# A change to a kernel

A Trainium2 kernel in raw Bass. Each change is traced through the code before it is run; then its result is given, and at the end why.

## The inputs

From the reference program:

~~~python
kernel_name = 'mk_seq_postln_d2_jaxref_r4_ad9d0a'
~~~

The reference program's inputs, by name, type and shape:

~~~text
L0_attn_x: float32 [2, 2048, 256]
L0_attn_ln1_g: float32 [256]
L0_attn_ln1_b: float32 [256]
L0_attn_in_proj_w: float32 [256, 1024]
L0_attn_conv_w: float32 [512, 1, 4]
L0_attn_conv_b: float32 [512]
L0_attn_x_proj_w: float32 [512, 32]
L0_attn_dt_proj_w: float32 [16, 512]
L0_attn_dt_proj_b: float32 [512]
L0_attn_A_log: float32 [512, 16]
L0_attn_D_skip: float32 [512]
L0_attn_out_proj_w: float32 [512, 256]
L0_attn_ln2_g: float32 [256]
L0_attn_ln2_b: float32 [256]
L0_attn_q_w: float32 [256, 256]
L0_attn_k_w: float32 [256, 64]
L0_attn_v_w: float32 [256, 64]
L0_attn_o_w: float32 [256, 256]
L0_attn_ln3_g: float32 [256]
L0_attn_ln3_b: float32 [256]
L0_attn_w1: float32 [256, 1024]
L0_attn_w2: float32 [1024, 256]
L0_attn_w3: float32 [256, 1024]
L0_ffn_centroids: float32 [8, 256]
L0_ffn_ln_g: float32 [256]
L0_ffn_ln_b: float32 [256]
L0_ffn_w1: float32 [8, 256, 1024]
L0_ffn_b1: float32 [8, 1024]
L0_ffn_w2: float32 [8, 1024, 256]
L0_ffn_b2: float32 [8, 256]
L1_attn_alpha: float32 []
L1_attn_Wq: float32 [256, 256]
L1_attn_bq: float32 [256]
L1_attn_Wk: float32 [256, 256]
L1_attn_bk: float32 [256]
L1_attn_Wv: float32 [256, 256]
L1_attn_bv: float32 [256]
L1_attn_W_o: float32 [16, 16, 16]
L1_attn_Wfc: float32 [256, 256]
L1_attn_bfc: float32 [256]
L1_ffn_w1: float32 [256, 1024]
L1_ffn_b1: float32 [1024]
L1_ffn_w2: float32 [1024, 256]
L1_ffn_b2: float32 [256]
~~~

## The kernel

This version passes the check below. Parts that the changes do not touch are left out, as marked.

~~~python
# ... lines 1 to 3 stand in the diff
from concourse import mybir
F32 = mybir.dt.float32
BF16 = mybir.dt.bfloat16
I32 = mybir.dt.int32
U32 = mybir.dt.uint32
ALU = mybir.AluOpType
ACT = mybir.ActivationFunctionType
AX = mybir.AxisListType
P = 128
B, L, D = 2, 2048, 256
T = B * L
NT = T // P
TPB = L // P
KD = D // P
CH = 512
TPC = CH // P
NC = T // CH
EPS = 1e-5
DI, DS, DC = 512, 16, 4
ND = DI // P
H, DH = 16, 16
KV = 4
PAIRS = ((0, 0), (0, 1), (0, 2), (1, 0), (1, 1), (2, 0))
KS = len(PAIRS) * DH
KM = KS + 3
MASKED = -1e30
FF = 1024
NF = FF // P
E = 8
CAP = T // E
WA_COLS, WB_COLS = 6144, 8192
class Chain:
    def __init__(self, eng, sem):
        self.eng, self.sem, self.n = eng, sem, 0
    def restart(self):
        self.eng.sem_clear(self.sem)
        self.n = 0
    def post(self, ins):
        ins.then_inc(self.sem, 1)
        self.n += 1
    def join(self):
        self.eng.wait_ge(self.sem, self.n)
    def __call__(self, ins):
        self.post(ins)
        self.join()
class Core:
    def __init__(self, nc, ctx, args, out):
        self.nc, self.ctx, self.a, self.out = nc, ctx, args, out
        sb = self.sb(ctx)
        self.X = sb("X", [P, NT, D], F32)
        self.WA = sb("WA", [P, WA_COLS], F32)
        self.WB = sb("WB", [P, WB_COLS], F32)
        self.ident = sb("ident", [P, P], F32)
        self.identb = sb("identb", [P, P], BF16)
        self.stats = sb("stats", [P, NT, 6], F32)
        self.mean = sb("mean", [P, NT], F32)
        self.rstd = sb("rstd", [P, NT], F32)
        self.lnt = sb("lnt", [P, 3, NT], F32)
        self.slots = sb("slots", [P, NT], U32)
        self.sorted = nc.dram_tensor("sorted", (T, D), F32, kind="Internal").ap()
        self.hidden = nc.dram_tensor("hidden", (T, D), F32, kind="Internal").ap()
        self.PS = ctx.enter_context(nc.psum_tensor("PS", [P, 8, CH], F32))
        self.chain_v = nc.alloc_semaphore("chain_v")
        self.chain_a = nc.alloc_semaphore("chain_a")
        self.first_sem = self.chain_a.num + 1
        self.stage_sems = []
        self.pool_sems = 0
    def sb(self, ctx):
        return lambda name, shape, dt: ctx.enter_context(self.nc.sbuf_tensor(name, shape, dt))
    def sem(self, name):
        self.stage_sems.append(
            self.nc.alloc_semaphore(name, num=self.first_sem + len(self.stage_sems)))
        return self.stage_sems[-1]
    def pool_dma_sem(self, name):
        self.pool_sems += 1
        return self.nc.alloc_semaphore(name, num=256 - self.pool_sems)
    def end_stage(self):
        if not self.stage_sems:
            return
        end = self.first_sem + len(self.stage_sems)
# ... lines 84 to 87 left out
    def sems(self, stage, names):
        return [self.sem(f"{stage}_{n}") for n in names.split()]
def each_tile(eng, body, n=NT):
# ... lines 91 to 93 left out
def row_stats(dve, k, tile, rows=None):
    return dve.bn_stats(k.stats[:, tile, :], k.X[:, tile, :] if rows is None else rows)
def tiles_of(first, n):
    return slice(first, first + n) if isinstance(first, int) else bass.ds(first, n)
def variances(dve, k, chain, var_ready, first=0, n=NT):
    tiles = tiles_of(first, n)
# ... lines 100 to 109 left out
def inverse_roots(dve, k, chain, std_ready, turn, first=0, n=NT):
    dve.wait_ge(std_ready, turn)
    chain(dve.reciprocal(k.rstd[:, tiles_of(first, n)], k.lnt[:, 0, 0:n]))
def finish_norm_dve(dve, k, chain, var_ready, std_ready, turn=1, first=0, n=NT):
    variances(dve, k, chain, var_ready, first, n)
    inverse_roots(dve, k, chain, std_ready, turn, first, n)
def finish_norm_act(act, k, var_ready, std_ready, turn=1, n=NT):
    act.wait_ge(var_ready, turn)
    act.activation(k.lnt[:, 0, 0:n], k.lnt[:, 2, 0:n], ACT.Sqrt).then_inc(std_ready, 1)
def normalised(dve, k, out, tile, rows=None):
    rows = k.X[:, tile, :] if rows is None else rows
# ... lines 121 to 128 left out
MB = ND // HALF
CYCLE = HALF * DS
SLOTS = NC * CYCLE
RING, BRING = 4, 4
def w_uses():
    order = []
    for c in range(-2, NC + 1):
        for kind, q, n in (("conv", c + 1, ND), ("out", c - 1, TPC // 2), ("bc", c + 1, 1),
                           ("turn", c + 2, KD), ("dt", c + 1, ND), ("xs", c + 2, ND),
                           ("gp", c + 2, ND)):
# ... lines 139 to 142 left out
    return sum(1 for i in range(g + 1) if i // CYCLE % (NC // B) != NC // B - 1)
def stage_mamba(k):
    nc, a, X, PS = k.nc, k.a, k.X, k.PS
    with ExitStack() as ctx:
        sb = k.sb(ctx)
# ... lines 148 to 152 left out
        hh = k.WB[:, 0:4096].rearrange("p (u m n) -> p u m n", u=RING, m=MB)
        hC = k.WB[:, 4096:6144].rearrange("p (u m n) -> p u m n", u=2, m=MB)
        Bs = k.WB[:, 6144:8192].rearrange("p (u n) -> p u n", u=BRING)
        gb = sb("m_gb", [P, 2, KD], F32)
# ... lines 157 to 161 left out
        negmean = sb("m_negmean", [P, NT], F32)
# ... lines 163 to 170 left out
        hn = sb("m_hn", [P, TPC, D], F32)
        hT = sb("m_hT", [P, KD, CH], F32)
# ... lines 173 to 188 left out
        use = w_uses()
        def bank(kind, q, m=0):
            return PS[:, 5 + use[kind, q, m] % 3, :]
        def full(eng, kind, q, m=0):
            eng.wait_ge(w_full, use[kind, q, m] + 1)
        def freed(kind, q, m=0):
# ... lines 195 to 477 left out
                def claim(kind, q, m=0):
                    i = use[kind, q, m]
                    if i >= 3:
                        pe.wait_ge(w_free[i % 3], i // 3)
# ... lines 482 to 500 left out
                def project(kind, q, m):
                    claim(kind, q, m)
                    i = m + (ND if kind == "gp" else 0)
                    for kd in range(KD):
                        mm = pe.matmul(bank(kind, q, m), in_w[:, kd, P * i:P * i + P],
                                       hT[:, kd, :], start=(kd == 0), stop=(kd == KD - 1))
                    mm.then_inc(w_full, 1)
# ... lines 508 to 589 left out
NHP = H // 2
QB = 4
NJ = TPB // QB
NS = 2 * B
NQ = NS * NJ * 2
QRING, ORING = 4, 3
REACH = 60
SIDE = P // 2
assert REACH <= SIDE
def causal_windows():
    scores = [[(i, CH * c, min(CH, P * (i + 1) - CH * c), P * i - CH * c, P * (c == J), 0)
               for i in range(QB * J, QB * J + QB) for c in range(J + 1)] for J in range(NJ)]
    turned = [[(j, max(P * j - CH * J, 0), CH - max(P * j - CH * J, 0), P * (j >= QB * J), 0)
               for j in [*range(QB * J, QB * J + QB), *range(QB * J)]] for J in range(NJ)]
    return scores, turned
def band_windows():
    scores, turned = [], []
    for J in range(NJ):
# ... lines 608 to 616 left out
def block_of(q):
    return q // (2 * NJ), q // 2 % NJ, q % 2
RUNS = ((0, 3, 0), (48, 2, 1), (80, 1, 2))
class Plan:
    def __init__(self, causal):
        scores, turned = causal_windows() if causal else band_windows()
        per = 1 if causal else 2
        rate, lead, build_lead, step = (4.2, 5, 5, 0.5) if causal else (2.0, 6, 6, 0.7)
        told, multiplied, projected, gap = (3, 6, 7, 0.7) if causal else (4.5, 8.5, 10, 0.9)
        span, apart = (12, (6, 18)) if causal else (9, (5, 10))
        self.windows, self.first = [], []
# ... lines 628 to 631 left out
        acts = []
        for n, (q, _) in enumerate(self.windows):
            acts += [(n, "turn", n, 0), (n + 0.25, "turn", n, 1), (n + 1.45, "pv", n)]
        maxima = [(q, hh, w) for q in range(NQ) for w in scores[block_of(q)[1]]
                  for hh in range(0, 4, per)]
        at, when, ended, began, reached = float("inf"), [], {}, {}, {}
        for q, hh, w in reversed(maxima):
# ... lines 639 to 646 left out
        self.last_max = {q: m for m, (q, _, _) in enumerate(maxima)}
        uses = []
# ... lines 649 to 657 left out
        need = []
# ... lines 659 to 662 left out
        end = float("inf")
        parts = ("q0", "r0", "q1", "r1", "k", "v") if causal else ("q0", "q1", "k0", "k1", "v0", "v1")
        prepared = []
# ... lines 666 to 669 left out
        for b, c, begin in reversed(prepared):
            for i, kind in enumerate(("t0", "t1") + parts):
                uses.append((begin + i * span / 8, kind, b, c))
        taken, placed = [], []
        for kind, way in (("rows", 1), ("out", 1), (None, -1)):
# ... lines 675 to 685 left out
        self.use, self.item, self.source, ready = {}, {}, [], {}
# ... lines 687 to 710 left out
        self.order = [a[1:] for a in sorted(acts, key=lambda a: a[0])]
        self.items = len(self.item)
def stage_attention(k, causal):
    nc, a, X, PS = k.nc, k.a, k.X, k.PS
    nk = KV // 2 if causal else NHP
    tag = "g" if causal else "w"
    plan = Plan(causal)
    order, wins, first, use = plan.order, plan.windows, plan.first, plan.use
    per = 1 if causal else 2
    KRING = 2 * NJ if causal else NJ
    slots = 3 if causal else 4
    wide = max(w[2] for _, w in wins)
    columns = NJ if causal else 1
    pre = "L0_attn_" if causal else "L1_attn_"
    with ExitStack() as ctx:
        sb = k.sb(ctx)
        QT = k.WB[0:KM, :].bitcast(BF16).rearrange("p (u h n) -> p u h n", u=QRING, h=NHP)
        o_w = k.WA[:, 0:4 * D].rearrange("p (g n) -> p g n", g=4)
        at = 4 * D
        q_w = k.WA[:, at:at + KD * D].rearrange("p (c n) -> p c n", c=KD)
# ... lines 731 to 776 left out
        KT = sb(tag + "_KT", [KM, KRING, nk, CH], BF16)
        hT = sb(tag + "_hT", [P, 2, KD, CH], F32)
        raw = sb(tag + "_raw", [P, slots, CH], F32)
        parts = sb(tag + "_parts", [P, slots, 3, CH], BF16)
        pT = sb(tag + "_pT", [P, 2, 4, wide], F32)
        Ot, rden, On = (sb(tag + n, [P, ORING, CH], F32) for n in ("_Ot", "_rden", "_On"))
        mxp = sb(tag + "_mxp", [P, 6, QB, 4, columns], F32)
        negm = sb(tag + "_negm", [P, 2, QB * 4], F32)
        mparts = sb(tag + "_mparts", [P, 2, 3, QB * 4], BF16)
        rowst = sb(tag + "_rowst", [3 * QB * 4, 2, P], BF16)
        d16 = sb(tag + "_d16", [P, ORING, QB * 4], F32)
        r16 = sb(tag + "_r16", [P, ORING, QB * 4], F32)
        def dram(name, shape, dt):
            return nc.dram_tensor(tag + name, shape, dt, kind="Internal").ap()
# ... lines 791 to 797 left out
        dn = dram("_dn", (4, 2, 4, CH), F32)
        dm = dram("_dm", (2, 3 * QB * 4, P), BF16)
        dc = dram("_dc", (2 * DH, L), F32)
# ... lines 801 to 809 left out
        stored = [k.sem(f"{tag}_stored{i}") for i in range(slots)]
        built = [k.sem(f"{tag}_built{i}") for i in range(QRING)]
        rows_st, rows_in, den_st, den_in, inv_st, inv_in = (
            [k.sem(f"{tag}_{n}{i}") for i in range(2)]
            for n in ("rows_st", "rows_in", "den_st", "den_in", "inv_st", "inv_in"))
# ... lines 815 to 819 left out
        def chunk(q):
            s, J, g = block_of(q)
            return NJ * s + J
        def region(s, c):
            return (NJ * s + c) % KRING
        def full(eng, *key):
            eng.wait_ge(w_full, use[key] + 1)
        def item(*key):
            return plan.item[key]
        def place(it, j):
            return 2 - j if not causal and plan.source[it][0][0] == "k" else j
        def item_rows(it):
            return 64 if causal and plan.source[it][0] == "k" else P
        def claim_raw(eng, it):
            if it >= slots:
                eng.wait_ge(cast2, it - slots + 1)
        def out_tiles(q, r):
            s, J, g = block_of(q)
            t = TPB * (s // 2) + QB * J + 2 * r
            return slice(t, t + 2)
        with nc.Block() as block:
            @block.sync
            def _(sp):
                def load(dst, src, **kw):
                    sp.dma_start(dst, src, **kw).then_inc(w_in, 16)
                    n_in[0] += 1
                def weight(dst, name):
                    load(dst, a[pre + name].rearrange("(c p) n -> p c n", p=P))
# ... lines 848 to 1335 left out
            def _(pe):
# ... lines 1337 to 1369 left out
                def claim(*key):
                    if use[key]:
                        pe.wait_ge(w_free, use[key])
                def project(dst, w, lo, n, side):
                    for kd in range(KD):
                        mm = pe.matmul(dst, w[:, kd, lo:lo + n], hT[:, side, kd, :], start=(kd == 0),
                                       stop=(kd == KD - 1))
                    return mm
                for what, *x in order:
                    if what == "max":
# ... lines 1380 to 1402 left out
                        mm.then_inc(mx, 1)
                    elif what == "turn":
# ... lines 1405 to 1407 left out
                        if n == first[q] and pair == 0:
                            pe.wait_ge(rows_in[q % 2], 16 * (q // 2 + 1))
                        if n:
                            pe.wait_ge(ex, 2 * n + pair - 1)
                        for h2 in range(2):
                            h = 4 * g + 2 * pair + h2
                            bank = PS[:, 2 * pair + h2, :]
# ... lines 1415 to 1423 left out
                        mm.then_inc(st, 1)
                    elif what == "pv":
                        n, = x
                        q, (j, at, width, _, _) = wins[n]
                        s, J, g = block_of(q)
                        opens, closes = n == first[q], n + 1 == first[q + 1]
                        pe.wait_ge(ex, 2 * n + 2)
                        if opens and q:
                            pe.wait_ge(o_out, q)
# ... lines 1433 to 1437 left out
                        mm.then_inc(pv, 1)
                    elif what == "use":
# ... lines 1440 to 1447 left out
                        elif kind == "out":
                            _, q, r = x
                            s, J, g = block_of(q)
                            pe.wait_ge(normed, q + 1)
                            for t in range(2):
                                i = 2 * r + t
                                mm = pe.matmul(PS[:, 7, D * t:D * t + D],
                                               On[:, q % ORING, P * i:P * i + P],
                                               o_w[:, 2 * (s % 2) + g, :], start=(t == 0),
                                               stop=(t == 1), skip_group_check=True)
                        elif kind in ("t0", "t1"):
                            _, b, c = x
                            kd = int(kind[1])
                            for j in range(QB):
                                t = TPB * b + QB * c + j
                                if causal:
                                    pe.wait_ge(hn_ready, QB * (NJ * b + c) + j + 1)
                                src = hn[:, j, :] if causal else X[:, t, :]
                                mm = pe.transpose(PS[:, 7, P * j:P * j + P],
                                                  src[:, P * kd:P * kd + P], k.ident[:, :])
                        elif kind[0] in "qrk":
                            w = {"q": q_w, "r": r_w if causal else None, "k": k_w}[kind[0]]
                            mm = project(PS[:, 7, :], w, P * int(kind[1:] or 0), P, x[2] % 2)
                        else:
                            tiles = range(QB) if causal else range(2 * int(kind[1]),
                                                                   2 * int(kind[1]) + 2)
                            n = 64 if causal else D
                            for i, t in enumerate(tiles):
                                for kd in range(KD):
                                    mm = pe.matmul(PS[:, 7, n * i:n * i + n],
                                                   hT[:, x[2] % 2, kd, P * t:P * t + P],
                                                   v_w[:, kd, :],
# ... lines 1480 to 1487 stand in the diff
    nc, a, X, PS = k.nc, k.a, k.X, k.PS
    swiglu, expert, gelu = (kind == x for x in ("swiglu", "expert", "gelu"))
    tag = "f" if gelu else kind[0]
    with ExitStack() as ctx:
        sb = k.sb(ctx)
        def weights(arena, at, c):
            return arena[:, at:at + 2048].rearrange("p (c n) -> p c n", c=c)
        if swiglu:
            w1, w3, w2 = [weights(k.WA, 0, KD)] * 2, weights(k.WA, 2048, KD), \
                [weights(k.WA, 4096, NF)] * 2
        elif expert:
            w1, w2 = ([weights(k.WB, 4096 * u + at, c) for u in range(2)]
                      for at, c in ((0, KD), (2048, NF)))
        else:
            w1, w2 = [weights(k.WB, 0, KD)] * 2, [weights(k.WB, 2048, NF)] * 2
        if not swiglu:
            nb = E if expert else 1
            b1r = sb(tag + "_b1r", [nb * NF, P], F32)
# ... lines 1506 to 1509 left out
        if not gelu:
            gb = sb(tag + "_gb", [P, 2, KD], F32)
        if not gelu:
            hn = sb(tag + "_hn", [P, 2, TPC, D], F32)
        hT = sb(tag + "_hT", [P, 2, KD, CH], F32)
# ... lines 1515 to 1517 left out
        (w_in, b_in, b2_in, b_T, ones_set, hn_ready, hnT, hT_ready, up, silu, G_ready, down, x_sum, x_out,
         var_ready, std_ready, renorm, freed, combined, stat) = k.sems(
            tag, "w_in b_in b2_in b_T ones hn_ready hnT hT_ready up silu G_ready down x_sum x_out "
            "var std renorm freed combined stat")
        w_e, rows_in = ([k.sem(f"{tag}_{n}{u}") for u in range(2)] for n in ("w_e", "rows"))
        stored = k.pool_dma_sem(tag + "_stored") if expert else k.sem(tag + "_stored")
# ... lines 1524 to 1529 left out
        with nc.Block() as block:
            @block.sync
            def _(sp):
# ... lines 1533 to 1543 left out
                if expert:
# ... lines 1545 to 1550 left out
                    rows = k.sorted.rearrange("(c j p) d -> c p j d", p=P, j=TPC)
                    with sp.Fori(0, NC // 2) as it:
                        for u in range(2):
# ... lines 1554 to 1557 left out
                            sp.dma_start(hn[:, u, :, :], rows[c]).then_inc(rows_in[u], 16)
                if gelu:
                    sp.dma_start(b1r[:, :], a["L1_ffn_b1"].rearrange("(f p) -> f p", p=P))\
                        .then_inc(b_in, 16)
                    sp.dma_start(b2[:, 0, :], a["L1_ffn_b2"].rearrange("(one d) -> one d", one=1)
                                 .broadcast_to([P, D])).then_inc(b2_in, 16)
                    o = k.out.rearrange("(c j p) d -> c p j d", p=P, j=TPC)
                    sp.sem_inc(freed, 2)
# ... lines 1566 to 1759 left out
                def transpose(c, it, u):
                    if expert:
                        pe.wait_ge(rows_in[u], 16 * it + 16)
                    elif swiglu:
                        pe.wait_ge(hn_ready, TPC * c + TPC)
                    for kd in range(KD):
                        for j in range(TPC):
                            src = X[:, TPC * c + j, :] if gelu else hn[:, u, j, :]
                            mm = pe.transpose(PS[:, 4 + kd, P * j:P * j + P],
                                              src[:, P * kd:P * kd + P], k.ident[:, :])
                        mm.then_inc(hnT, 1)
# ... lines 1771 to 2341 left out
def kernel(**inputs):
# ... lines 2343 to 2346 left out
    for name, value in {**inputs, **constants()}.items():
# ... lines 2348 to 2350 left out
        args[name] = nc.dram_tensor(f"in_{name}", v.shape, mybir.dt.from_np(v.dtype),
# ... lines 2352 to 2356 left out
~~~

## The check

Each version is built for the chip and then run in the instruction-level simulator with its race detector on. The run must end, and the outputs must be finite and agree with the reference within bounds. A version can fail by a data race, a semaphore race, a deadlock, NaN or inf, wrong values, a read of memory that it has not written, or a refusal by the build. The simulator fills memory that was never written with NaN and refuses most reads of bytes that still belong to an earlier tile.

## Change 1, to the kernel above

~~~diff
--- before.py
+++ after.py
@@ -1,3 +1,4 @@
+import math
 from contextlib import ExitStack
 import numpy as np
 import concourse.bass as bass
@@ -1480,8 +1481,573 @@
                                                    start=(i == 0 and kd == 0),
                                                    stop=(kd == KD - 1), skip_group_check=True)
                         mm.then_inc(w_full, 1)
+MAX_BANKS = (4, 5, 7)
+KQ = DH + 1
+class CausalPlan:
+    def __init__(self):
+        scores, turned = causal_windows()
+        lead, build_lead, step, rate = 5, 6, 0.6, 1.06
+        told, multiplied, projected, gap = 4.5, 9, 10.5, 0.7
+        span, apart = 12, (6, 18)
+        self.windows, self.first = [], []
+        for q in range(NQ):
+            self.first.append(len(self.windows))
+            self.windows += [(q, w) for w in turned[block_of(q)[1]]]
+        self.first.append(len(self.windows))
+        acts = []
+        for n in range(len(self.windows)):
+            acts += [(n, "turn", n, 0), (n + 0.25, "turn", n, 1), (n + 1.45, "pv", n)]
+        maxima = [(q, w) for q in range(NQ) for w in scores[block_of(q)[1]]]
+        at, when, ended, began = float("inf"), [], {}, {}
+        for q, w in reversed(maxima):
+            at = min(at, self.first[q] - lead)
+            ended.setdefault(q, at)
+            at -= 1 / rate
+            began[q] = math.floor(at) - 0.02
+            when.append(math.floor(at))
+        when.reverse()
+        self.last_max = {}
+        for m, ((q, w), n) in enumerate(zip(maxima, when)):
+            early, late = (0.6, 0.65) if m and when[m - 1] == n else (-0.01, 0.24)
+            acts += [(n + early, "max", 2 * m, q, 2, w), (n + late, "max", 2 * m + 1, q, 0, w)]
+            self.last_max[q] = 2 * m + 1
+        uses = []
+        for q in range(NQ):
+            closed = self.first[q + 1] + 0.45
+            uses.append((ended[q] + 1.0, "rows", q))
+            uses += [(closed + projected + 1.2 * gap * r, "out", q, r) for r in range(2)]
+            acts += [(ended[q] + 0.1, "parts", q), (closed + 0.2, "den", q),
+                     (closed + told / 2, "den_in", q), (closed + told, "inv", q),
+                     (closed + told + 0.1, "inv_out", q),
+                     (closed + (told + multiplied) / 2 - 0.2, "inv_in", q),
+                     (closed + multiplied, "mul", q)]
+        need = []
+        for u in range(NS * NJ):
+            need.append(began[2 * u])
+            acts.append((need[u] - build_lead, "build", u))
+        end = float("inf")
+        prepared = []
+        for b in reversed(range(B)):
+            for c in reversed(range(NJ)):
+                end = min(need[2 * NJ * b + c] - build_lead - 5 * step - 1, end - apart[b])
+                prepared.append((b, c, end - span))
+        for b, c, begin in reversed(prepared):
+            for i, kind in enumerate(("t0", "t1", "q0", "r0", "q1", "r1", "k", "v")):
+                uses.append((begin + i * span / 8, kind, b, c))
+        taken, placed = [], []
+        for kind, way in (("rows", 1), ("out", 1), (None, -1)):
+            chosen = [x for x in uses if x[1] == kind or kind is None and
+                      x[1] not in ("rows", "out")]
+            limit = None
+            for p, *key in sorted(chosen, key=lambda x: way * x[0]):
+                p = p if limit is None else way * max(way * p, way * limit)
+                for y in sorted(taken, key=lambda y: way * y):
+                    if abs(y - p) < gap - 1e-9:
+                        p = y + way * gap
+                limit = p
+                taken.append(p)
+                placed.append((p, *key))
+        self.use, self.item, self.source, ready = {}, {}, [], {}
+        for i, (at, *key) in enumerate(sorted(placed)):
+            self.use[tuple(key)] = i
+            acts.append((at, "use", *key))
+            kind = key[0]
+            if kind == "out" and key[2] and key[1] % 2 and block_of(key[1])[0] % 2:
+                acts.append((at + 1.0, "stats", key[1]))
+            if kind == "rows":
+                acts.append((at + 2 * step, "rows_in", *key[1:]))
+            if kind == "t0":
+                acts.append((at - 4 * step, "hn", *key[1:]))
+            if kind in ("r0", "r1", "k"):
+                it = len(self.item)
+                self.item[("q" + kind[1] if kind[0] == "r" else kind, *key[1:])] = it
+                self.source.append(tuple(key))
+                acts += [(at + step, "sum", it), (at + step * 3, "store", it, *key)]
+                ready[key[1], key[2]] = at + step * 3
+            if kind == "v":
+                acts.append((at + 2 * step, "store_v", *key[1:]))
+        for u, p in enumerate(need):
+            assert ready[u // (2 * NJ), u % NJ] < p - build_lead
+        self.order = [a[1:] for a in sorted(acts, key=lambda a: a[0])]
+        self.ring, i = {}, 0
+        for what, *x in self.order:
+            if what == "max":
+                self.ring["max", x[0]] = i
+                i += 2
+            elif what == "use":
+                self.ring[tuple(x)] = i
+                i += 1
 def stage_causal_attention(k):
-    stage_attention(k, True)
+    nc, a, X, PS = k.nc, k.a, k.X, k.PS
+    nk = KV // 2
+    plan = CausalPlan()
+    order, wins, first, use, ring = plan.order, plan.windows, plan.first, plan.use, plan.ring
+    KRING = 2 * NJ
+    slots = 3
+    pre = "L0_attn_"
+    with ExitStack() as ctx:
+        sb = k.sb(ctx)
+        KT = k.WB[:, :].rearrange("p (u g n) -> p u g n", u=KRING, g=nk)
+        o_w = k.WA[:, 0:4 * D].rearrange("p (g n) -> p g n", g=4)
+        at = 4 * D
+        q_w = k.WA[:, at:at + KD * D].rearrange("p (c n) -> p c n", c=KD)
+        at += KD * D
+        r_w = k.WA[:, at:at + KD * D].rearrange("p (c n) -> p c n", c=KD)
+        at += KD * D
+        k_w = k.WA[:, at:at + KD * P].rearrange("p (c n) -> p c n", c=KD)
+        at += KD * P
+        v_w = k.WA[:, at:at + KD * 64].rearrange("p (c n) -> p c n", c=KD)
+        at += KD * 64
+        V = k.WA[:, at:at + KRING * QB * nk * 32].rearrange(
+            "p (u t h d) -> p u t h d", u=KRING, t=QB, h=nk)
+        cs = sb("g_cs", [P, 2, L], F32)
+        rope = sb("g_rope", [P, TPB, 2, DH], F32)
+        gb = sb("g_gb", [P, 2, KD], F32)
+        negmean = sb("g_negmean", [P, NT], F32)
+        hn = sb("g_hn", [P, QB, D], F32)
+        turned_by = sb("g_tb", [P, slots, CH], F32)
+        mask_q = sb("g_mq", [P, CH], BF16)
+        mask_k = sb("g_mk", [P, P], BF16)
+        Vst = sb("g_Vst", [P, QB, 2 * nk, 32], F32)
+        QT = sb("g_QT", [P, QRING, nk, CH], F32)
+        hT = sb("g_hT", [P, 2, KD, CH], F32)
+        raw = sb("g_raw", [P, slots, CH], F32)
+        pT = sb("g_pT", [P, 2, 4, CH], F32)
+        Ot, rden, On = (sb("g" + n, [P, ORING, CH], F32) for n in ("_Ot", "_rden", "_On"))
+        mxp = sb("g_mxp", [P, 6, QB, 4, NJ], F32)
+        negm = sb("g_negm", [P, 2, QB * 4], F32)
+        rowst = sb("g_rowst", [QB * 4, 2, P], F32)
+        d16 = sb("g_d16", [P, ORING, QB * 4], F32)
+        r16 = sb("g_r16", [P, ORING, QB * 4], F32)
+        def dram(name, shape):
+            return nc.dram_tensor("g" + name, shape, F32, kind="Internal").ap()
+        dq = dram("_dq", (B, 2, NJ, P, CH))
+        dk = dram("_dk", (B, NJ, KV * DH, CH))
+        dv = dram("_dv", (B, NJ, P, QB, 2 * nk, 32))
+        dn = dram("_dn", (4, 2, 4, CH))
+        dm = dram("_dm", (2, QB * 4, P))
+        dc = dram("_dc", (2 * DH, L))
+        (w_in, zeroed, swapped, norm_ready, rope_mm, rope_out, rope_st, cs_in, ones_set, v_set,
+         hn_ready, w_full, summed, v_stored, mx, m_red, st, ex, pv, o_out, inv_done, normed,
+         x_out, var_ready, std_ready) = k.sems(
+            "g", "w_in zeroed swapped norm_ready rope_mm rope_out rope_st cs_in ones_set v_set "
+            "hn_ready w_full summed v_stored mx m_red st ex pv o_out inv_done normed "
+            "x_out var std")
+        bank_free = [k.sem(f"g_bank_free{i}") for i in range(3)]
+        stored = [k.sem(f"g_stored{i}") for i in range(slots)]
+        built = [k.sem(f"g_built{i}") for i in range(QRING)]
+        rows_st, rows_in, den_st, den_in, inv_st, inv_in = (
+            [k.sem(f"g_{n}{i}") for i in range(2)]
+            for n in ("rows_st", "rows_in", "den_st", "den_in", "inv_st", "inv_in"))
+        N_BUILD = 4 + 4 + 1
+        n_in = [0]
+        def chunk(q):
+            s, J, g = block_of(q)
+            return NJ * s + J
+        def region(s, c):
+            return (NJ * s + c) % KRING
+        def rows_of(hh, n):
+            return slice(32 * hh, 32 * hh + n)
+        def bank(i):
+            return PS[:, MAX_BANKS[i % 3], :]
+        def full(eng, *key):
+            eng.wait_ge(w_full, use[key] + 1)
+        def emptied(eng, *key):
+            i = ring[key]
+            eng.wait_ge(bank_free[i % 3], i // 3 + 1)
+        def item(*key):
+            return plan.item[key]
+        def item_rows(it):
+            return 64 if plan.source[it][0] == "k" else P
+        def claim_raw(eng, it):
+            if it >= slots:
+                eng.wait_ge(stored[it % slots], 16 * (it // slots))
+        def out_tiles(q, r):
+            s, J, g = block_of(q)
+            t = TPB * (s // 2) + QB * J + 2 * r
+            return slice(t, t + 2)
+        with nc.Block() as block:
+            @block.sync
+            def _(sp):
+                def load(dst, src, **kw):
+                    sp.dma_start(dst, src, **kw).then_inc(w_in, 16)
+                    n_in[0] += 1
+                def weight(dst, name):
+                    load(dst, a[pre + name].rearrange("(c p) n -> p c n", p=P))
+                load(rope[:, :, :, :], a["c_rope"])
+                for i, name in enumerate(("ln2_g", "ln2_b")):
+                    load(gb[:, i, :], a[pre + name].rearrange("(c p) -> p c", p=P),
+                         allow_slow_non_contiguous=True)
+                weight(q_w, "q_w")
+                weight(k_w[:, :, 0:64], "k_w")
+                weight(v_w, "v_w")
+                load(mask_q[:, CH - P:CH], a["c_mask_q"])
+                load(mask_k[:, :], a["c_mask_k"])
+                sp.wait_ge(zeroed, 1)
+                wo = a[pre + "o_w"].rearrange("(g h d) n -> h d g n", h=4, d=DH)
+                for h in range(4):
+                    load(o_w[rows_of(h, DH), :, :], wo[h])
+                sp.wait_ge(rope_out, NJ)
+                sp.dma_start(dc, pT[0:2 * DH, 0, :, :].rearrange("p c n -> p (c n)"))\
+                    .then_inc(rope_st, 16)
+                sp.wait_ge(rope_st, 16)
+                for i in range(2):
+                    for h in range(NHP):
+                        sp.dma_start(cs[DH * h:DH * h + DH, i, :], dc[DH * i:DH * i + DH, :])\
+                            .then_inc(cs_in, 16)
+                sp.wait_ge(ones_set, 1)
+                for what, *x in order:
+                    if what == "store":
+                        it, kind, b, c = x
+                        sp.wait_ge(summed, it + 1)
+                        dst = dk[b, c] if kind[0] == "k" else dq[b, int(kind[1]), c]
+                        sp.dma_start(dst, raw[0:item_rows(it), it % slots, :])\
+                            .then_inc(stored[it % slots], 16)
+                    elif what == "store_v":
+                        b, c = x
+                        emptied(sp, "v", b, c)
+                        sp.dma_start(dv[b, c], Vst[:, :, :, :]).then_inc(v_stored, 16)
+                    elif what == "build":
+                        u, = x
+                        s, c = u // NJ, u % NJ
+                        b, half = s // 2, s % 2
+                        for kind in (f"q{half}", "k"):
+                            it = item(kind, b, c)
+                            sp.wait_ge(stored[it % slots], 16 * (it // slots + 1))
+                        sp.wait_ge(v_stored, 16 * (NJ * b + c + 1))
+                        if u >= QRING:
+                            sp.wait_ge(pv, first[2 * (u - QRING) + 2])
+                        q_src = dq[b, half, c].rearrange("(g h d) t -> h d g t", h=4, d=DH)
+                        k_src = dk[b, c, nk * DH * half:nk * DH * half + nk * DH, :]\
+                            .rearrange("(g d) t -> d g t", d=DH)
+                        for h in range(4):
+                            sp.dma_start(QT[rows_of(h, DH), u % QRING, :, :], q_src[h])\
+                                .then_inc(built[u % QRING], 16)
+                            sp.dma_start(KT[rows_of(h, DH), region(s, c), :, :], k_src)\
+                                .then_inc(built[u % QRING], 16)
+                        sp.dma_start(V[:, region(s, c), :, :, :],
+                                     dv[b, c, :, :, nk * half:nk * half + nk, :])\
+                            .then_inc(built[u % QRING], 16)
+                    elif what == "use" and x[0] == "rows":
+                        q = x[1]
+                        emptied(sp, "rows", q)
+                        if q >= 2:
+                            sp.wait_ge(rows_in[q % 2], 16 * (q // 2))
+                        sp.dma_start(dm[q % 2], rowst[:, q % 2, :]).then_inc(rows_st[q % 2], 16)
+                    elif what == "rows_in":
+                        q, = x
+                        s, J, g = block_of(q)
+                        sp.wait_ge(rows_st[q % 2], 16 * (q // 2 + 1))
+                        sp.dma_start(QT[DH:P:32, chunk(q) % QRING, g, :],
+                                     dm[q % 2].rearrange("(h i) t -> h (i t)", h=4))\
+                            .then_inc(rows_in[q % 2], 16)
+                    elif what == "den":
+                        q, = x
+                        sp.wait_ge(o_out, q + 1)
+                        if q >= 2:
+                            sp.wait_ge(normed, q - 1)
+                        sp.dma_start(dn[q % 4, 0], Ot[DH:P:32, q % ORING, :])\
+                            .then_inc(den_st[q % 2], 16)
+                    elif what == "den_in":
+                        q, = x
+                        sp.wait_ge(den_st[q % 2], 16 * (q // 2 + 1))
+                        sp.dma_start(d16[:, q % ORING, :],
+                                     dn[q % 4, 0].rearrange("h (i e) -> (h i) e", e=QB * 4))\
+                            .then_inc(den_in[q % 2], 16)
+                    elif what == "inv_out":
+                        q, = x
+                        sp.wait_ge(inv_done, q + 1)
+                        sp.dma_start(dn[q % 4, 1].rearrange("h (i e) -> (h i) e", e=QB * 4),
+                                     r16[:, q % ORING, :]).then_inc(inv_st[q % 2], 16)
+                    elif what == "inv_in":
+                        q, = x
+                        sp.wait_ge(inv_st[q % 2], 16 * (q // 2 + 1))
+                        for h in range(4):
+                            sp.dma_start(rden[rows_of(h, 32), q % ORING, :],
+                                         dn[q % 4, 1, h].unsqueeze(0).broadcast_to([32, CH]))\
+                                .then_inc(inv_in[q % 2], 16)
+            N_IN = n_in[0]
+            @block.gpsimd
+            def _(pool):
+                pool.memset(o_w, 0.0).then_inc(zeroed, 1)
+                pool.memset(KT, 1.0).then_inc(ones_set, 1)
+                pool.wait_ge(w_in, 16 * N_IN)
+                for j in range(2):
+                    to, of = (slice(DH // 2 * i, DH // 2 * i + DH // 2) for i in (j, 1 - j))
+                    for kd in range(KD):
+                        q_in, q_out = (w[:, kd, :].rearrange("p (h d) -> p h d", d=DH)
+                                       for w in (q_w, r_w))
+                        pool.tensor_copy(q_out[:, :, to], q_in[:, :, of])
+                        k_in, k_out = (k_w[:, kd, n:n + 64].rearrange("p (h d) -> p h d", d=DH)
+                                       for n in (0, 64))
+                        pool.tensor_copy(k_out[:, :, to], k_in[:, :, of]).then_inc(swapped, 1)
+                pool.wait_ge(norm_ready, 1)
+                for what, *x in order:
+                    if what == "hn":
+                        b, c = x
+                        i = NJ * b + c
+                        if i:
+                            full(pool, "t1", (i - 1) // NJ, (i - 1) % NJ)
+                        for j in range(QB):
+                            t = TPB * b + QB * c + j
+                            pool.tensor_scalar(hn[:, j, :], X[:, t, :], negmean[:, t:t + 1],
+                                               k.rstd[:, t:t + 1], ALU.add, ALU.mult)\
+                                .then_inc(hn_ready, 1)
+                    elif what == "sum":
+                        it, = x
+                        n = item_rows(it)
+                        emptied(pool, *plan.source[it])
+                        now = raw[0:n, it % slots, :]
+                        pool.tensor_tensor(now, now, turned_by[0:n, it % slots, :], ALU.add)\
+                            .then_inc(summed, 1)
+                    elif what == "mul":
+                        q, = x
+                        pool.wait_ge(inv_in[q % 2], 64 * (q // 2 + 1))
+                        if q >= ORING:
+                            full(pool, "out", q - ORING, 1)
+                        pool.tensor_tensor(On[:, q % ORING, :], Ot[:, q % ORING, :],
+                                           rden[:, q % ORING, :], ALU.mult).then_inc(normed, 1)
+            @block.scalar
+            def _(act):
+                finish_norm_act(act, k, var_ready, std_ready)
+                for c in range(NJ):
+                    act.wait_ge(rope_mm, c + 1)
+                    act.activation(pT[0:2 * DH, 0, c, :], PS[0:2 * DH, c, :], ACT.Copy)\
+                        .then_inc(rope_out, 1)
+                act.wait_ge(rope_st, 16)
+                act.wait_ge(w_in, 16 * N_IN)
+                act.wait_ge(v_set, 2)
+                act.preload_act_table(ACT.Exp)
+                for what, *x in order:
+                    if what == "turn":
+                        n, pair = x
+                        q, (j, at, width, _, _) = wins[n]
+                        act.wait_ge(st, 2 * n + pair + 1)
+                        if pair == 0 and n >= 2:
+                            act.wait_ge(pv, n - 1)
+                        act.activation(pT[:, n % 2, 2 * pair:2 * pair + 2, 0:width],
+                                       PS[:, 2 * pair:2 * pair + 2, at:at + width],
+                                       ACT.Exp, scale=DH ** -0.5).then_inc(ex, 1)
+                    elif what == "pv":
+                        n, = x
+                        q = wins[n][0]
+                        if n + 1 == first[q + 1]:
+                            act.wait_ge(pv, n + 1)
+                            if q >= ORING:
+                                act.wait_ge(normed, q - ORING + 1)
+                            act.activation(Ot[:, q % ORING, :], PS[:, 6, :], ACT.Copy)\
+                                .then_inc(o_out, 1)
+                    elif what == "use" and x[0] == "rows":
+                        q, i = x[1], ring[tuple(x)]
+                        full(act, "rows", q)
+                        if q >= 2:
+                            act.wait_ge(rows_st[q % 2], 16 * (q // 2))
+                        act.activation(rowst[:, q % 2, :], bank(i)[0:QB * 4, 0:P], ACT.Copy)\
+                            .then_inc(bank_free[i % 3], 1)
+                    elif what == "use" and x[0] in ("t0", "t1"):
+                        kd, side, i = int(x[0][1]), x[2] % 2, ring[tuple(x)]
+                        full(act, *x)
+                        act.activation(hT[:, side, kd, :], bank(i), ACT.Identity,
+                                       scale=gb[:, 0, kd:kd + 1], bias=gb[:, 1, kd:kd + 1])\
+                            .then_inc(bank_free[i % 3], 1)
+                    elif what == "use" and x[0] == "v":
+                        _, b, c = x
+                        i = ring[tuple(x)]
+                        full(act, *x)
+                        if b or c:
+                            act.wait_ge(v_stored, 16 * (NJ * b + c))
+                        act.activation(Vst[:, :, :, 0:DH],
+                                       bank(i)[:, 0:QB * 64].rearrange("p (t h d) -> p t h d",
+                                                                       t=QB, d=DH), ACT.Copy)\
+                            .then_inc(bank_free[i % 3], 1)
+            @block.vector
+            def _(dve):
+                chain = Chain(dve, k.chain_v)
+                chain.restart()
+                finish_norm_dve(dve, k, chain, var_ready, std_ready)
+                chain(dve.tensor_scalar(negmean[:, :], k.mean[:, :], -1.0, None, ALU.mult))
+                dve.sem_inc(norm_ready, 1)
+                chain(dve.memset(mask_q[:, 0:CH - P], 0.0))
+                dve.memset(Vst[:, :, :, :], 0.0).then_inc(v_set, 1)
+                dve.wait_ge(v_set, 1)
+                dve.memset(Vst[:, :, :, DH:DH + 1], 1.0).then_inc(v_set, 1)
+                dve.wait_ge(w_in, 16 * N_IN)
+                dve.wait_ge(cs_in, 16 * 2 * NHP)
+                for what, *x in order:
+                    if what == "max":
+                        m, q, hh, (i, k0, width, m0, m_width, m_at) = x
+                        for e in range(2):
+                            r = ring["max", m] + e
+                            dve.wait_ge(mx, 2 * m + e + 1)
+                            scores = bank(r)[:, 0:width]
+                            to = mxp[:, q % 6, i % QB, hh + e, k0 // CH:k0 // CH + 1]
+                            if m_width:
+                                ins = dve.tensor_tensor_reduce(
+                                    out=scores, in0=scores, in1=mask_q[:, CH - width:CH],
+                                    scale=1.0, scalar=-3e38, op0=ALU.add, op1=ALU.max,
+                                    accum_out=to)
+                            else:
+                                ins = dve.tensor_reduce(to, scores, AX.X, ALU.max)
+                            ins.then_inc(bank_free[r % 3], 1)
+                    elif what == "parts":
+                        q, = x
+                        J = block_of(q)[1]
+                        end = ring["max", plan.last_max[q]] + 2
+                        for r in range(end - 3, end):
+                            dve.wait_ge(bank_free[r % 3], r // 3 + 1)
+                        if q >= 2:
+                            full(dve, "rows", q - 2)
+                        dve.tensor_reduce(
+                            negm[:, q % 2, :].rearrange("p (h i) -> p h i", h=4),
+                            mxp[:, q % 6, :, :, 0:J + 1].rearrange("p i h c -> p h i c"),
+                            AX.X, ALU.max, negate=True).then_inc(m_red, 1)
+                    elif what == "inv":
+                        q, = x
+                        dve.wait_ge(den_in[q % 2], 16 * (q // 2 + 1))
+                        dve.reciprocal(r16[:, q % ORING, :], d16[:, q % ORING, :])\
+                            .then_inc(inv_done, 1)
+                    elif what == "use" and x[0] == "out":
+                        _, q, r = x
+                        i, tiles = ring[tuple(x)], out_tiles(q, r)
+                        full(dve, *x)
+                        dve.tensor_tensor(X[:, tiles, :], X[:, tiles, :],
+                                          bank(i).rearrange("p (t d) -> p t d", t=2), ALU.add)\
+                            .then_inc(bank_free[i % 3], 1)
+                    elif what == "stats":
+                        q, = x
+                        s, J, g = block_of(q)
+                        for r in range(2):
+                            emptied(dve, "out", q, r)
+                        for t in range(TPB * (s // 2) + QB * J, TPB * (s // 2) + QB * J + QB):
+                            row_stats(dve, k, t).then_inc(x_out, 1)
+                    elif what == "use" and x[0] in ("q0", "r0", "q1", "r1"):
+                        _, b, c = x
+                        it, i = item("q" + x[0][1], b, c), ring[tuple(x)]
+                        full(dve, *x)
+                        rot = int(x[0][0] == "r")
+                        if not rot:
+                            claim_raw(dve, it)
+                        to = turned_by if rot else raw
+                        dve.tensor_tensor(to[:, it % slots, :], bank(i),
+                                          cs[:, rot, CH * c:CH * c + CH], ALU.mult)\
+                            .then_inc(bank_free[i % 3], 1)
+                    elif what == "use" and x[0] == "k":
+                        _, b, c = x
+                        it, i = item(*x), ring[tuple(x)]
+                        full(dve, *x)
+                        claim_raw(dve, it)
+                        for rot, to in ((0, raw), (1, turned_by)):
+                            rows = slice(64 * rot, 64 * rot + 64)
+                            ins = dve.tensor_tensor(to[0:64, it % slots, :], bank(i)[rows, :],
+                                                    cs[rows, rot, CH * c:CH * c + CH], ALU.mult)
+                        ins.then_inc(bank_free[i % 3], 1)
+            @block.tensor
+            def _(pe):
+                pe.wait_ge(w_in, 16 * N_IN)
+                for c in range(NJ):
+                    for i in range(QB):
+                        t = QB * c + i
+                        mm = pe.transpose(PS[0:2 * DH, c, P * i:P * i + P],
+                                          rope[:, t, :, :].rearrange("p a d -> p (a d)"),
+                                          k.ident[:, :])
+                    mm.then_inc(rope_mm, 1)
+                pe.wait_ge(swapped, 2 * KD)
+                pe.wait_ge(rope_out, NJ)
+                def claim(i):
+                    if i >= 3:
+                        pe.wait_ge(bank_free[i % 3], i // 3)
+                def project(dst, w, lo, n, side):
+                    for kd in range(KD):
+                        mm = pe.matmul(dst, w[:, kd, lo:lo + n], hT[:, side, kd, :], start=(kd == 0),
+                                       stop=(kd == KD - 1))
+                    return mm
+                for what, *x in order:
+                    if what == "max":
+                        m, q, hh, (i, k0, width, *_) = x
+                        s, J, g = block_of(q)
+                        u = chunk(q)
+                        if plan.last_max.get(q - 1, -1) + 1 == m:
+                            pe.wait_ge(built[u % QRING], 16 * N_BUILD * (u // QRING + 1))
+                        for e in range(2):
+                            claim(ring["max", m] + e)
+                        for e in range(2):
+                            rows = rows_of(hh + e, DH)
+                            pe.matmul(bank(ring["max", m] + e)[:, 0:width],
+                                      QT[rows, u % QRING, g, P * (i % QB):P * (i % QB) + P],
+                                      KT[rows, region(s, k0 // CH), g, 0:width],
+                                      start=True, stop=True).then_inc(mx, 1)
+                    elif what == "turn":
+                        n, pair = x
+                        q, (j, at, width, m_width, m_at) = wins[n]
+                        s, J, g = block_of(q)
+                        if n == first[q] and pair == 0:
+                            pe.wait_ge(rows_in[q % 2], 16 * (q // 2 + 1))
+                        if n:
+                            pe.wait_ge(ex, 2 * n + pair - 1)
+                        for hh in (2 * pair, 2 * pair + 1):
+                            rows = rows_of(hh, KQ)
+                            mm = pe.matmul(PS[:, hh, at:at + width],
+                                           KT[rows, region(s, j // QB), g,
+                                              P * (j % QB):P * (j % QB) + P],
+                                           QT[rows, chunk(q) % QRING, g, at:at + width],
+                                           start=True, stop=not m_width)
+                        if m_width:
+                            for hh in (2 * pair, 2 * pair + 1):
+                                mm = pe.matmul(PS[:, hh, at:at + m_width], k.identb[:, :],
+                                               mask_k[:, m_at:m_at + m_width],
+                                               start=False, stop=True)
+                        mm.then_inc(st, 1)
+                    elif what == "pv":
+                        n, = x
+                        q, (j, at, width, _, _) = wins[n]
+                        s, J, g = block_of(q)
+                        opens, closes = n == first[q], n + 1 == first[q + 1]
+                        pe.wait_ge(ex, 2 * n + 2)
+                        if opens and q:
+                            pe.wait_ge(o_out, q)
+                        for hh in range(4):
+                            mm = pe.matmul(PS[rows_of(hh, 32), 6, at:at + width],
+                                           V[:, region(s, j // QB), j % QB, g, :],
+                                           pT[:, n % 2, hh, 0:width], start=opens,
+                                           stop=closes, skip_group_check=True)
+                        mm.then_inc(pv, 1)
+                    elif what == "use":
+                        kind, i = x[0], ring[tuple(x)]
+                        claim(i)
+                        if kind == "rows":
+                            q = x[1]
+                            pe.wait_ge(m_red, q + 1)
+                            mm = pe.transpose(bank(i)[0:QB * 4, 0:P], negm[:, q % 2, :],
+                                              k.ident[:, :])
+                        elif kind == "out":
+                            _, q, r = x
+                            s, J, g = block_of(q)
+                            pe.wait_ge(normed, q + 1)
+                            for t in range(2):
+                                tile = 2 * r + t
+                                mm = pe.matmul(bank(i)[:, D * t:D * t + D],
+                                               On[:, q % ORING, P * tile:P * tile + P],
+                                               o_w[:, 2 * (s % 2) + g, :], start=(t == 0),
+                                               stop=(t == 1), skip_group_check=True)
+                        elif kind in ("t0", "t1"):
+                            _, b, c = x
+                            kd = int(kind[1])
+                            for j in range(QB):
+                                pe.wait_ge(hn_ready, QB * (NJ * b + c) + j + 1)
+                                mm = pe.transpose(bank(i)[:, P * j:P * j + P],
+                                                  hn[:, j, P * kd:P * kd + P], k.ident[:, :])
+                        elif kind == "v":
+                            for t in range(QB):
+                                for kd in range(KD):
+                                    mm = pe.matmul(bank(i)[:, 64 * t:64 * t + 64],
+                                                   hT[:, x[2] % 2, kd, P * t:P * t + P],
+                                                   v_w[:, kd, :],
+                                                   start=(t == 0 and kd == 0),
+                                                   stop=(kd == KD - 1), skip_group_check=True)
+                        else:
+                            w = {"q": q_w, "r": r_w, "k": k_w}[kind[0]]
+                            mm = project(bank(i), w, P * int(kind[1:] or 0), P, x[2] % 2)
+                        mm.then_inc(w_full, 1)
 def stage_band_attention(k):
     stage_attention(k, False)
 def stage_mlp(k, kind):
~~~

### Trace

1. The hunks.
 - Hunk 1 adds `import math`.
 - Hunk 2 adds `MAX_BANKS = (4, 5, 7)`, `KQ = 17` and `CausalPlan`, with a `ring` that numbers every use of these three banks.
 - Hunk 2 also replaces the body of `stage_causal_attention`. KT moves to WB in fp32, and QT becomes an fp32 tile of 32-row groups. V sits in WA and the running max in row 16 of QT. The semaphores `bank_free[0..2]` replace `w_free`, and evacuation is split between ScalarE and VectorE. `stage_band_attention` is not altered.

2. Space.
 - WA: 1024 (`o_w`) + 512 + 512 + 256 + 128 + V at 8·4·2·32 = 2048 gives 4480 columns of 6144.
 - WB: 8·2·512 = 8192 columns, exactly full.
 - Stage tiles: `cs` 16384, `QT` 16384, `pT` 16384, `Ot`/`rden`/`On` 18432, `hT` 8192, `raw` and `turned_by` 12288, and the small ones, about 100.8 KB. The persistent tiles take about 92.4 KB. The sum is near 193 KB, below the 208 KiB the Trainium skill gives as usable.

3. Are the 17-row operands defined? `pool.memset(KT, 1.0)` fills row 16 of each group, and the build writes only `rows_of(h, DH)`, so row 16 stays 1. QT row 16 is written through `QT[DH:P:32, ...]` by `rows_in`. The PE waits for that with `pe.wait_ge(rows_in[q % 2], 16 * (q // 2 + 1))` before the first turn of q. Rows 17 to 31 are never read by `rows_of(hh, KQ)`.

4. Could two row tiles write one PSUM bank at once? In "turn" each `hh` writes its own bank `PS[:, hh]`. In "max" the two `e` values use consecutive ring entries, hence two different banks. "pv" splits bank 6 by 32-partition column groups with full-height rows. Those pairs are separate. The mask matmul uses the full array in the bank its 32-row matmul just wrote. The Trainium skill says MATMULs start and complete in program order but gives a measured collision of row tiles only within one tiling mode, so this point remains slightly open.

5. Ring reuse of QT and KT. `sp.wait_ge(pv, first[2 * (u - QRING) + 2])` for u = 4 waits for `first[2]`, all windows of q = 0 and 1, which are the users of QT slot 0. KT region u % 8 last served unit u − 8, of stream s − 2, whose last unit is at most u − 4 − 1. Closed by that wait.

6. `raw` and `turned_by`. Items run q0, q1, k per chunk, so item 3 reuses slot 0 and waits `stored[0] >= 16`. The store follows `summed`, which is after the pool read `turned_by`. The r write follows the same item's claim on VectorE. No conflict.

7. "parts" reads `mxp`. The loop `for r in range(end - 3, end)` waits on all three banks up to the last max, so VectorE's own writes are covered by semaphores.

8. Now the first projections. `hT` is written by ScalarE:
 `act.activation(hT[:, side, kd, :], bank(i), ACT.Identity, ...).then_inc(bank_free[i % 3], 1)` for `t0` and `t1`.
 It is read by the PE in `project` (moving operand `hT[:, side, kd, :]`) and by the "v" branch. Which wait orders the read after the write? In the `else` branch the lines are `w = {...}[kind[0]]` and `mm = project(bank(i), ...)`. The only wait before them is `claim(i)`:
 `if i >= 3: pe.wait_ge(bank_free[i % 3], i // 3)`.
 This establishes that ring entry i − 3 has been emptied. Taken with the PE's earlier claims, all entries up to i − 3 are emptied, but not i − 2 or i − 1.

9. Does the plan keep `t1` at least three ring entries before `q0`? Take the first chunk, b = 0, c = 0. Causal windows per q are 4, 4, 8, 8, 12, 12, 16, 16, so `first[6]` = 48. Running the max loop backwards at 1/1.06 = 0.943 per window:
 - `ended[6]` = 43 and it has 16 maxima, so they begin near 27.9;
 - q = 5 and 4 begin near 16.6 and 5.3;
 - q = 3 and 2 near −2.3 and −9.8;
 - q = 1 and 0 near −13.6 and −17.4.
 `need[0]` is about −18. The chunk ends near −18 − 6 − 3 − 1 = −28 and begins near −40. Uses are 1.5 apart: t0 at −40, t1 at −38.5, q0 at −37, r0 at −35.5.

10. Could other entries fall between `t1` and `q0`? Max entries start near −18. "rows" come after `ended[q]`, "out" later still. Chunk 1 begins near −32, after `q0`. Backward placement with gap 0.7 keeps the sort order through `limit`. So the ring is `t0` = 0, `t1` = 1, `q0` = 2, `r0` = 3.

11. Walk the PE. `t0` (i = 0) has no claim; it waits `hn_ready` up to 4 and transposes into bank 4. `t1` (i = 1) has no claim and goes into bank 5. `q0` (i = 2) has no claim, because 2 < 3, and the PE goes straight to matmuls reading `hT[:, 0, 0, :]` and `hT[:, 0, 1, :]`. ScalarE is then still behind `full(act, *x)` for `t1`, which needs the last t1 transpose to finish, then must stream 512 columns. For `r0` (i = 3) the claim is `bank_free[0] >= 1`, covering t0 but still not t1. Only `q1` (i = 4) waits `bank_free[1] >= 1`.

12. Does some other line close it? The PE's loop prologue waits `w_in`, `swapped` and `rope_out`. `hn_ready` comes from the pool, before the transposes, and says nothing of ScalarE. The "turn", "pv" and "max" branches do not stand between these entries. There is no semaphore for `hT` in the `k.sems` list. The older stage used one work bank, where `claim(*key)` with `w_free >= use[key]` meant that every earlier use had been emptied; the three-bank rotation loses that ordering.

13. What would be seen? ScalarE's write and the PE's read of `hT[:, 0, 0:2, :]` lie on different engines with nothing between them. The engines synchronise only through semaphores, as the Trainium skill states, so this is an unordered read and write of SBUF, on every schedule. The stale bytes could also show as NaN or as never-written data, but the unordered pair is the root and the race detector is on.

14. Remaining places. "rows" waits `m_red`; "out" waits `normed`; stores wait `emptied` or `summed`; Vst reuse waits `v_stored`. Each waits on an entry earlier in `order`, so no deadlock appears.

15. Weighing: the missing order between the ScalarE evacuation of `t0`/`t1` and the first `q0`/`r0` projections is certain and is met at the start of the main loop, ahead of the possible doubt in step 4. The forecast is a data race on `hT`.

Verdict before the run: it fails with a data race (chance of passing: 5 in 100).

### Result

The version read memory that it had not written, or went out of bounds.

~~~text
RuntimeError: Attempt to read data for sbuf tensor g_hT (id: 47) accessed memory that's potentially conflicting with
  - m_sg (line 73, 
~~~

## Trying a fix

Steps 8 to 12 found this. The refused read of `g_hT` (id 47) is the PE's, before ScalarE's write; the bytes still belong to `m_sg`, to which line 73 belongs, and the message is cut there. The projections and `v` must wait for both `t0` and `t1` evacuations.

~~~diff
--- before.py
+++ after.py
@@ -2038,4 +2038,6 @@
                                                   hn[:, j, P * kd:P * kd + P], k.ident[:, :])
                         elif kind == "v":
+                            for turned in ("t0", "t1"):
+                                emptied(pe, turned, *x[1:])
                             for t in range(QB):
                                 for kd in range(KD):
@@ -2046,4 +2048,6 @@
                                                    stop=(kd == KD - 1), skip_group_check=True)
                         else:
+                            for turned in ("t0", "t1"):
+                                emptied(pe, turned, *x[1:])
                             w = {"q": q_w, "r": r_w, "k": k_w}[kind[0]]
                             mm = project(bank(i), w, P * int(kind[1:] or 0), P, x[2] % 2)
~~~

Each wait counts the increments that ScalarE attaches to its `hT` writes, and both writes stand earlier in `order`, so no cycle appears. Later increments on the same semaphore follow the PE's claims, so no semaphore race arises. No space is added. The main risk is a second fault further on, in the mixed row tiles, the slot reuse or the accuracy of the new stage, which the early stop would have hidden. Chance of passing: 73 in 100.

The patched version passed the check.

The run confirms that the two waits clear the refusal and that no later fault stops the check; the version was not run on a chip. The patch cures the fault and keeps the three-bank ring. No run tested either hunk alone: `v` follows `q0` of its chunk in the PE's order, so its waits look redundant once `project` has them.

## Why change 1 failed

The deciding rule is the check's own: it refuses most reads of bytes that still belong to an earlier tensor, this matmul's read among them. Before the change, `claim` waited for `w_free` at `use[key]`, every earlier use of the single work bank. That covered both `hT` writes, provided that their evacuations raise `w_free`; the lines that would show it are left out. A chip would be harmed too: the Trainium skill's architecture page says engines synchronise only through semaphores, so the matmul could multiply stale bytes.

The trace in hindsight. Steps 8 to 12 reached the true cause, and their ring numbers and claim values hold on recount. The error is in step 13, which says "The stale bytes could also show as NaN or as never-written data, but the unordered pair is the root and the race detector is on", and so ranks the race report first. Step 15 and the verdict repeat that ranking.

That assumed, unchecked, that the detector speaks before the ownership check. In this run the ownership check spoke first, and step 11 holds part of the ground for it: `q0` is the first reader of a fresh tile, with no claim, and here its read came before ScalarE's write. From the third chunk on, when a side of `hT` already holds data, "max" entries stand between `t1` and `q0` in the ring, so the PE's claims cover both evacuations and the gap is closed.

Step 4 left a small doubt about mixed tile shapes. The patched version does not touch those matmuls and passes the check.

To carry over. When one work bank becomes a rotating ring, check each reader of an SBUF tile that had been ordered only by the wait for the previous bank use. If the unordered read is the first use of a fresh tile, the reader runs before the writer's write, and the read is of a kind that the check refuses (most reads, not all), forecast the unwritten-memory refusal ahead of the race report.
